# A change to a kernel

A Trainium2 kernel in Tile for eight cores. Each change is traced through the code before it is run; then its result is given, and at the end why.

## The inputs

From the reference program:

~~~python
kernel_name = 'mk_sandwich_d1_jaxref_r2_320b6b'
~~~

The reference program's inputs, by name, type and shape, before any split over the cores:

~~~text
L0_attn_x: bfloat16 [8, 1024, 512]
L0_attn_Wq: bfloat16 [512, 512]
L0_attn_bq: bfloat16 [512]
L0_attn_Wk: bfloat16 [512, 512]
L0_attn_bk: bfloat16 [512]
L0_attn_Wv: bfloat16 [512, 512]
L0_attn_bv: bfloat16 [512]
L0_attn_Wo: bfloat16 [512, 512]
L0_attn_bo: bfloat16 [512]
L0_ffn_weight: bfloat16 [512, 512]
~~~

## The kernel

This version passes the check below.

~~~python
import ml_dtypes
import numpy as np
import concourse.bass as bass
import concourse.tile as tile
from concourse import mybir
from concourse.libnrt import (
    PhysicalAddress,
    get_dma_mask_from_physical,
    logical_to_physical_core_id,
)
DT = mybir.dt
A = mybir.AluOpType
AF = mybir.ActivationFunctionType
AX = mybir.AxisListType
F32, BF, FP = DT.float32, DT.bfloat16, DT.float16
D, T, NT, NH = 512, 1024, 8, 16
EPS = 1e-5
QS = float(1.0 / np.sqrt(32.0))
MAGIC = 1536.0
def input_shard_spec():
    return {"L0_attn_x": (("core_a", "core_b", "hbm"), None, None)}
def _hadamard():
    h = np.array([[1.0]])
    while h.shape[0] < D:
        h = np.block([[h, h], [h, -h]])
    return h
def _bf_consts():
    ident = np.eye(128)
    had = _hadamard().reshape(4, 128, D).transpose(1, 0, 2).reshape(128, 4 * D)
    sel = np.zeros((128, 128))
    sel[0:2, :] = 1.0
    p, q = np.arange(128)[:, None], np.arange(64)[None, :]
    even = np.where(p < 64, (p <= q), True).astype(np.float64)
    first = np.where(p < 64, (p <= q), False).astype(np.float64)
    odd = np.where(p >= 64, (p - 64 <= q), True).astype(np.float64)
    m0 = np.concatenate([first, odd] + [even, odd] * 3, axis=1)
    m1 = np.concatenate([even, odd] * 4, axis=1)
    return np.concatenate([ident, sel, m0, m1, had], axis=1).astype(ml_dtypes.bfloat16)
def _f_consts():
    p = np.arange(128, dtype=np.float64)
    c = np.zeros((128, 8), np.float32)
    c[:, 0] = np.where(p < 64, p - 32, p - 160)
    c[:, 1] = p - 96
    c[:, 2] = EPS
    c[:, 3] = -MAGIC
    c[:, 4] = np.log(1e-5 * np.sqrt(512.0))
    c[:, 5] = MAGIC
    return c
def kernel(tc: tile.TileContext, ins: dict, outs: list) -> None:
    nc = tc.nc
    v, g_, a, pe, sp = nc.vector, nc.gpsimd, nc.scalar, nc.tensor, nc.sync
    out = outs[0]
    x = ins["L0_attn_x"][0].rearrange("(t p) d -> p t d", p=128)
    cb = nc.inline_tensor(_bf_consts(), name="cbf")
    cf = nc.inline_tensor(_f_consts(), name="cf32")
    with (
        tc.tile_pool(name="w", bufs=1) as w,
        tc.tile_pool(name="k", bufs=3) as k,
        tc.tile_pool(name="pss", bufs=2, space=bass.MemoryType.PSUM) as pss,
        tc.tile_pool(name="psm", bufs=4, space=bass.MemoryType.PSUM) as psm,
    ):
        def ps(shape, dt=F32, name="m"):
            return psm.tile(shape, dt, name=name, tag="m")
        recv = [w.tile([128, 7, D], BF, name=f"recv{t}") for t in range(NT)]
        res = [w.tile([128, D], BF, name=f"res{t}") for t in range(NT)]
        with tc.collective(
            replica_groups=[list(range(8))], shared_outs=[r[:] for r in recv], sems=NT
        ) as cc:
            a.preload_act_table_set("natural_log_exp_and_others")
            cbt = w.tile([128, 256 + 1024 + 4 * D], BF, name="cbt")
            cft = w.tile([128, 8], F32, name="cft")
            xs = [w.tile([128, 2, D], BF, name=f"x{i}") for i in range(4)]
            W = {n: k.tile([128, 4, D], BF, name="W" + n, tag="Wn", bufs=4) for n in "qkvof"}
            dram = {n: ins[f] for n, f in dict(q="L0_attn_Wq", k="L0_attn_Wk", v="L0_attn_Wv", o="L0_attn_Wo", f="L0_ffn_weight").items()}
            bcol = {n: w.tile([128, 4], BF, name="b" + n) for n in "qkv"}
            bo0 = w.tile([128, D], BF, name="bo0")
            def wload(n, eng):
                eng.dma_start(out=W[n][:], in_=dram[n].rearrange("(a p) i -> p a i", p=128))
            sp.dma_start(out=xs[0][:], in_=x[:, 0:2, :])
            a.dma_start(out=cbt[:, 0:256], in_=cb[:, 0:256])
            wload("q", sp)
            a.dma_start(out=cft[:], in_=cf[:, :])
            sp.dma_start(out=xs[1][:], in_=x[:, 2:4, :])
            wload("k", sp)
            wload("v", sp)
            sp.dma_start(out=xs[2][:], in_=x[:, 4:6, :])
            sp.dma_start(out=xs[3][:], in_=x[:, 6:8, :])
            for n in "qkv":
                sp.dma_start(out=bcol[n][:], in_=ins["L0_attn_b" + n].rearrange("(c p) -> p c", p=128))
            sp.dma_start(out=cbt[:, 256:], in_=cb[:, 256:])
            wload("o", sp)
            wload("f", sp)
            g_.memset(bo0[:], 0.0)
            sp.dma_start(out=bo0[0:1, :], in_=ins["L0_attn_bo"][None, :])
            identb = cbt[:, 0:128]
            sel = cbt[:, 128:256]
            msk = [cbt[:, 256:768], cbt[:, 768:1280]]
            had = cbt[:, 1280:].rearrange("p (c d) -> p c d", c=4)
            identh = w.tile([128, 128], FP, name="identh")
            v.tensor_copy(identh[:], identb)
            bE, bO, cEps, cNM, cLF, cM = (cft[:, i : i + 1] for i in range(6))
            WT = {n: w.tile([128, 4, D], BF if n in "qkvf" else FP, name="WT" + n) for n in "qkvof"}
            def wtrans(src, c2, name):
                p_ = ps([128, 2, D], BF, name="wtp")
                for j in range(2):
                    for o in range(4):
                        pe.transpose(p_[:, j, o * 128 : o * 128 + 128], src[:, o, (2 * c2 + j) * 128 : (2 * c2 + j) * 128 + 128], identb)
                return p_
            def wprep(n, engs):
                for c2 in range(2):
                    p_ = wtrans(W[n], c2, n)
                    if engs[c2] == "a":
                        a.copy(WT[n][:, 2 * c2 : 2 * c2 + 2, :], p_[:])
                    else:
                        v.tensor_copy(WT[n][:, 2 * c2 : 2 * c2 + 2, :], p_[:])
            def center(n, src):
                st = k.tile([128, 4, 6], F32, name="cst")
                mv = k.tile([128, 4, 2], F32, name="cmv")
                for c2 in range(2):
                    p_ = wtrans(src, c2, n)
                    for j in range(2):
                        c = 2 * c2 + j
                        v.bn_stats(st[:, c, :], p_[:, j, :])
                        v.bn_aggr(mv[:, c, :], st[:, c, :])
                        v.tensor_scalar(WT[n][:, c, :], p_[:, j, :], mv[:, c, 0:1], None, A.subtract)
            mv = w.tile([128, NT, 2], F32, name="mv1")
            lnv = w.tile([128, NT], F32, name="lnv")
            r1 = w.tile([128, NT], F32, name="r1")
            lnr1 = w.tile([128, NT], F32, name="lnr1")
            sgx = w.tile([128, NT], F32, name="sgx")
            e1 = w.tile([128, NT], F32, name="e1")
            xn = [w.tile([128, D], FP, name=f"xn{t}") for t in range(NT)]
            xT = [w.tile([128, 4, 512], FP, name=f"xT{h}") for h in range(2)]
            def ln1(i):
                sl = slice(2 * i, 2 * i + 2)
                for t in (2 * i, 2 * i + 1):
                    st = k.tile([128, 6], F32, name="st1")
                    v.bn_stats(st[:], xs[i][:, t % 2, :])
                    v.bn_aggr(mv[:, t, :], st[:])
                a.activation(lnv[:, sl], mv[:, sl, 1], AF.Ln, bias=cEps)
                a.activation(r1[:, sl], lnv[:, sl], AF.Exp, scale=-0.5)
                for t in (2 * i, 2 * i + 1):
                    v.tensor_scalar(xn[t][:], xs[i][:, t % 2, :], mv[:, t, 0:1], r1[:, t : t + 1], A.subtract, A.mult)
                    p_ = ps([128, 4, 128], FP, name="xtp")
                    for c in range(4):
                        pe.transpose(p_[:, c, :], xn[t][:, c * 128 : c * 128 + 128], identh[:])
                    dst = xT[t // 4][:, :, (t % 4) * 128 : (t % 4) * 128 + 128]
                    if t % 2:
                        v.tensor_copy(dst, p_[:])
                    else:
                        a.copy(dst, p_[:])
                a.activation(sgx[:, sl], lnv[:, sl], AF.Exp, scale=0.5)
                g_.tensor_scalar(lnr1[:, sl], lnv[:, sl], -0.5, None, A.mult)
                g_.tensor_tensor(e1[:, sl], r1[:, sl], r1[:, sl], A.mult)
                g_.tensor_scalar(e1[:, sl], e1[:, sl], EPS, None, A.mult)
            bqs = w.tile([128, 4], F32, name="bqs")
            bkf = w.tile([128, 4], F32, name="bkf")
            QT = [[w.tile([128, 512], FP, name=f"QT{g}{h}") for h in range(2)] for g in range(4)]
            KT = [[w.tile([128, 4, 128], FP, name=f"KT{g}{h}") for h in range(2)] for g in range(4)]
            KR = [[w.tile([128, 4, 128], FP, name=f"KR{g}{h}") for h in range(2)] for g in range(4)]
            V1 = [w.tile([128, NH, 33], FP, name=f"V1{t}") for t in range(NT)]
            V2 = [w.tile([128, NH, 33], FP, name=f"V2{t}") for t in range(NT)]
            def biases():
                v.tensor_scalar(bqs[:], bcol["q"][:], QS, None, A.mult)
                v.tensor_copy(bkf[:], bcol["k"][:])
                for t in range(NT):
                    g_.memset(V1[t][:, :, 32:33], 1.0)
                g_.memset(V2[0][64:128, :, :], 0.0)
                for g in range(4):
                    g_.memset(KR[g][0][:, 0, 64:128], 0.0)
            def qk(g, h):
                q_ = ps([128, 512])
                for c in range(4):
                    pe.matmul(q_[:], WT["q"][:, c, g * 128 : g * 128 + 128], xT[h][:, c, :], start=c == 0, stop=c == 3)
                a.activation(QT[g][h][:], q_[:], AF.Identity, bias=bqs[:, g : g + 1], scale=QS)
                k_ = ps([128, 4, 128])
                for c in range(4):
                    pe.matmul(k_[:].rearrange("p a b -> p (a b)"), WT["k"][:, c, g * 128 : g * 128 + 128], xT[h][:, c, :], start=c == 0, stop=c == 3)
                a.activation(KT[g][h][:], k_[:], AF.Identity, bias=bkf[:, g : g + 1])
                v.tensor_copy(KR[g][h][:, :, 0:64], KT[g][h][:, :, 0:64])
                v.tensor_copy(KR[g][h][:, 1:4, 64:128], KT[g][h][:, 0:3, 64:128])
                if h == 1:
                    v.tensor_copy(KR[g][1][:, 0, 64:128], KT[g][0][:, 3, 64:128])
            def vproj(t):
                p_ = ps([128, 512])
                for c in range(4):
                    pe.matmul(p_[:], xT[t // 4][:, c, (t % 4) * 128 : (t % 4) * 128 + 128], WT["v"][:, c, :], start=c == 0, stop=c == 3)
                v.tensor_copy(V1[t][:, :, 0:32], p_[:].rearrange("p (h d) -> p h d", h=NH))
                v.tensor_copy(V2[t][0:64, :, :], V1[t][0:64, :, :])
                if t + 1 < NT:
                    v.tensor_copy(V2[t + 1][64:128, :, :], V1[t][64:128, :, :])
            On = [w.tile([128, 4, D], FP, name=f"On{h}") for h in range(2)]
            def att(g, h, pr):
                s = pss.tile([128, 2, 4, 2, 64], F32, name="s")
                for i in range(2):
                    r = slice(32 * (2 * pr + i), 32 * (2 * pr + i) + 32)
                    for qb in range(8):
                        kk = KT if qb % 2 else KR
                        pe.matmul(s[:, i, qb // 2, qb % 2, :], kk[g][h][r, qb // 2, :], QT[g][h][r, qb * 64 : qb * 64 + 64], start=True, stop=True)
                P = k.tile([128, 2, 4, 2, 64], BF, name="P")
                a.activation(P[:, :, :, 0, :], s[:, :, :, 0, :], AF.Exp, bias=bE)
                a.activation(P[:, :, :, 1, :], s[:, :, :, 1, :], AF.Exp, bias=bO)
                Pf = P[:].rearrange("p i m e q -> p i (m e q)")
                eng = g_ if pr == 0 else v
                eng.tensor_tensor(Pf, Pf, msk[h].unsqueeze(1).broadcast_to([128, 2, 512]), A.mult)
                o = ps([128, 4, 2, 33])
                for qb in range(8):
                    for i in range(2):
                        hd = 4 * g + 2 * pr + i
                        m = 4 * h + qb // 2
                        vv = V1 if qb % 2 else V2
                        e = qb % 2
                        pe.matmul(o[64 * e : 64 * e + 64, qb // 2, i, :], P[:, i, qb // 2, e, :], vv[m][:, hd, :], start=True, stop=True)
                rd = k.tile([128, 4, 2], F32, name="rd")
                v.reciprocal(rd[:], o[:, :, :, 32])
                h0 = (4 * g + 2 * pr) * 32
                dst = On[h][:, :, h0 : h0 + 64].rearrange("p t (i d) -> p t i d", i=2)
                v.tensor_tensor(dst, o[:, :, :, 0:32], rd[:].unsqueeze(3).broadcast_to([128, 4, 2, 32]), A.mult)
            brow = w.tile([128, D], FP, name="brow")
            def bias_row():
                bvb = k.tile([128, 4, 128], BF, name="bvb", tag="u", bufs=2)
                v.tensor_copy(bvb[:], bcol["v"][:].unsqueeze(2).broadcast_to([128, 4, 128]))
                p_ = ps([128, D])
                for c in range(4):
                    pe.matmul(p_[:], bvb[:, c, :], WT["o"][:, c, :], start=c == 0, stop=False)
                pe.matmul(p_[:], sel, bo0[:], start=False, stop=True)
                st = k.tile([128, 6], F32, name="stb")
                m_ = k.tile([128, 2], F32, name="mvb")
                v.bn_stats(st[:], p_[:])
                v.bn_aggr(m_[:], st[:])
                full = w.tile([128, D], F32, name="bfull")
                hi = k.tile([128, D], FP, name="bhi", tag="u", bufs=2)
                v.tensor_scalar(full[:], p_[:], m_[:, 0:1], None, A.subtract)
                v.tensor_copy(hi[:], full[:])
                v.tensor_tensor(brow[:], full[:], hi[:], A.subtract)
                v.tensor_copy(brow[0:1, :], hi[0:1, :])
            def tern():
                sc = w.tile([128, 4], F32, name="sc")
                th = w.tile([128, 4], F32, name="th")
                nth = w.tile([128, 4], F32, name="nth")
                tt = k.tile([128, 4, D], BF, name="tt", tag="Wn", bufs=4)
                v.tensor_reduce(sc[:], W["f"][:], AX.X, A.add, apply_absolute_value=True)
                v.tensor_scalar(sc[:], sc[:], 1.0 / D, 1e-5, A.mult, A.max)
                v.tensor_scalar(th[:], sc[:], 0.5, None, A.mult)
                v.tensor_scalar(nth[:], sc[:], -0.5, None, A.mult)
                for o in range(4):
                    u = k.tile([128, D], BF, name="u", tag="u", bufs=2)
                    v.tensor_scalar(u[:], W["f"][:, o, :], nth[:, o : o + 1], sc[:, o : o + 1], A.is_lt, A.mult)
                    v.tensor_scalar(tt[:, o, :], W["f"][:, o, :], th[:, o : o + 1], sc[:, o : o + 1], A.is_gt, A.mult)
                    v.tensor_tensor(tt[:, o, :], tt[:, o, :], u[:], A.subtract)
                center("f", tt)
            def tail(t):
                h, tl = t // 4, t % 4
                p_ = ps([128, 4, 128], FP, name="otp")
                for c in range(4):
                    pe.transpose(p_[:, c, :], On[h][:, tl, c * 128 : c * 128 + 128], identh[:])
                OT = k.tile([128, 4, 128], FP, name="OT", tag="T3", bufs=4)
                a.copy(OT[:], p_[:])
                y = ps([128, D])
                pe.matmul(y[:], sel, brow[:], start=True, stop=False)
                for c in range(4):
                    pe.matmul(y[:], OT[:, c, :], WT["o"][:, c, :], start=False, stop=c == 3)
                junk = k.tile([128, D], BF, name="junk", tag="junk", bufs=2)
                s1 = k.tile([128, 8], F32, name="s1")
                a.activation(junk[:], y[:], AF.Square, accum_out=s1[:, 0:1])
                a.activation(s1[:, 1:2], s1[:, 0:1], AF.Ln, bias=cEps, scale=1.0 / D)
                a.activation(s1[:, 2:3], s1[:, 1:2], AF.Exp, bias=lnr1[:, t : t + 1], scale=-0.5)
                xm = k.tile([128, D], FP, name="xm")
                v.scalar_tensor_tensor(xm[:], y[:], s1[:, 2:3], xn[t][:], A.mult, A.add)
                p_ = ps([128, 4, 128], FP, name="xmp")
                for c in range(4):
                    pe.transpose(p_[:, c, :], xm[:, c * 128 : c * 128 + 128], identh[:])
                xmT = k.tile([128, 4, 128], FP, name="xmT", tag="T3", bufs=4)
                v.tensor_copy(xmT[:], p_[:])
                junk2 = k.tile([128, D], BF, name="junk2", tag="junk", bufs=2)
                a.activation(junk2[:], xm[:], AF.Square, accum_out=s1[:, 3:4])
                w_ = k.tile([128, 8], F32, name="w_")
                v.tensor_scalar(w_[:, 0:1], s1[:, 3:4], 1.0 / D, e1[:, t : t + 1], A.mult, A.add)
                a.activation(s1[:, 4:5], w_[:, 0:1], AF.Ln)
                a.activation(s1[:, 5:6], s1[:, 4:5], AF.Exp, bias=cLF, scale=0.5)
                xh = ps([128, D])
                for c in range(4):
                    pe.matmul(xh[:], xmT[:, c, :], had[:, c, :], start=c == 0, stop=c == 3)
                v.tensor_reduce(w_[:, 1:2], xh[:], AX.X, A.max, apply_absolute_value=True)
                v.tensor_scalar(w_[:, 2:3], w_[:, 1:2], s1[:, 5:6], 1.0 / 7.0, A.max, A.mult)
                v.reciprocal(w_[:, 3:4], w_[:, 2:3])
                qm = k.tile([128, D], FP, name="qm")
                v.tensor_scalar(qm[:], xh[:], w_[:, 3:4], MAGIC, A.mult, A.add)
                v.tensor_scalar(w_[:, 4:5], w_[:, 3:4], w_[:, 3:4], EPS * D, A.mult, A.mult)
                v.tensor_scalar(w_[:, 5:6], w_[:, 4:5], w_[:, 0:1], None, A.mult)
                x1 = k.tile([128, D], FP, name="x1")
                v.tensor_scalar(x1[:], xm[:], sgx[:, t : t + 1], mv[:, t, 0:1], A.mult, A.add)
                p_ = ps([128, 4, 128], FP, name="qp")
                for c in range(4):
                    pe.transpose(p_[:, c, :], qm[:, c * 128 : c * 128 + 128], identh[:])
                qT = k.tile([128, 4, 128], FP, name="qT", tag="T3", bufs=4)
                v.tensor_scalar(qT[:], p_[:], -MAGIC, 7.0, A.add, A.min)
                f = ps([128, D])
                for c in range(4):
                    pe.matmul(f[:], qT[:, c, :], WT["f"][:, c, :], start=c == 0, stop=c == 3)
                junk3 = k.tile([128, D], BF, name="junk3", tag="junk", bufs=2)
                a.activation(junk3[:], f[:], AF.Square, accum_out=s1[:, 6:7])
                s2 = k.tile([128, 2], F32, name="s2")
                a.activation(s2[:, 0:1], s1[:, 6:7], AF.Ln, bias=w_[:, 5:6], scale=1.0 / D)
                a.activation(s2[:, 1:2], s2[:, 0:1], AF.Exp, scale=-0.5)
                v.scalar_tensor_tensor(res[t][:], f[:], s2[:, 1:2], x1[:], A.mult, A.add)
            wprep("q", "av")
            ln1(0)
            ln1(1)
            wprep("k", "av")
            biases()
            for g in range(4):
                qk(g, 0)
            wprep("v", "av")
            for t in range(4):
                vproj(t)
            ln1(2)
            ln1(3)
            for g in range(4):
                for pr in range(2):
                    att(g, 0, pr)
            for g in range(4):
                qk(g, 1)
            for t in range(4, 8):
                vproj(t)
            center("o", W["o"])
            bias_row()
            for g in range(4):
                for pr in range(2):
                    att(g, 1, pr)
            tern()
            for t in range(NT):
                tail(t)
            def routes(arm):
                lg = arm.logical
                base = lg - lg % 8
                phys = [logical_to_physical_core_id(base + r, arm.node_id_4) for r in range(8)]
                return lg % 8, phys
            for arm in tc.SwitchCoreId([mybir.EngineType.Pool, mybir.EngineType.SP], n=256):
                rank, phys = routes(arm)
                if rank:
                    root = PhysicalAddress.from_phys(phys[0], node_id=arm.node_id_4)
                    mask = get_dma_mask_from_physical(phys[rank], phys[0])
                    for t in range(NT):
                        cc.remote_dma(
                            recv[t][:, rank - 1, :],
                            res[t][:],
                            remote_sem=cc.sems[t],
                            pid=root.pnc,
                            routing_id=root.rid,
                            dma_engine_mask=mask,
                        )
                else:
                    cc.wait_entry_barrier(synchronizes=[r[:] for r in recv])
                    inc = sum(get_dma_mask_from_physical(phys[r], phys[0]).bit_count() for r in range(1, 8))
                    for t in range(NT):
                        sp.dma_start(out=out[0, t * 128 : t * 128 + 128, :], in_=res[t][:])
                        cc.wait_inc(cc.sems[t], inc, acquire=[recv[t][:]])
                        sp.dma_start(
                            out=out[1:8, t * 128 : t * 128 + 128, :].rearrange("r p d -> p r d"),
                            in_=recv[t][:],
                        )
~~~

## The check

Each version is built for the chip and then run in the instruction-level simulator with its race detector on. The run must end, and the outputs must be finite and agree with the reference within bounds. A version can fail by a data race, a semaphore race, a deadlock, NaN or inf, wrong values, a read of memory that it has not written, or a refusal by the build. The simulator fills memory that was never written with NaN and refuses most reads of bytes that still belong to an earlier tile. Tile gives a tile its slot at its first write; tiles of one tag take their slots in the order in which the code first writes them, while other ready work may be reordered; a deadlock over slots is found when the kernel is built. The race detector takes semaphore waits and drains, with what follows from them, as order. Queue order serves between TensorE's matmuls and transposes, except in the row-tile case below; on another engine it does not order a compute instruction's write after an earlier compute instruction's read, whatever the distance. It also counts as data races, when nothing orders them, two engines on one PSUM bank and 32-partition quadrant, reads included; two matmuls from different row tiles of one tiling mode into one bank and quadrant; and two Pool instructions in which different Q7 cores both read or both write the same 16 partitions, the cores being counted from each operand's start partition. A wait on an engine's compute instruction covers its earlier compute instructions. Most reads of SBUF or PSUM bytes last written under another tensor's name are refused, padding included.

## Change 1, to the kernel above

~~~diff
--- before.py
+++ after.py
@@ -56,20 +56,19 @@
     with (
         tc.tile_pool(name="w", bufs=1) as w,
         tc.tile_pool(name="k", bufs=3) as k,
-        tc.tile_pool(name="pss", bufs=2, space=bass.MemoryType.PSUM) as pss,
-        tc.tile_pool(name="psm", bufs=4, space=bass.MemoryType.PSUM) as psm,
+        tc.tile_pool(name="pss", bufs=3, space=bass.MemoryType.PSUM) as pss,
+        tc.tile_pool(name="psm", bufs=5, space=bass.MemoryType.PSUM) as psm,
     ):
         def ps(shape, dt=F32, name="m"):
             return psm.tile(shape, dt, name=name, tag="m")
         recv = [w.tile([128, 7, D], BF, name=f"recv{t}") for t in range(NT)]
-        res = [w.tile([128, D], BF, name=f"res{t}") for t in range(NT)]
         with tc.collective(
             replica_groups=[list(range(8))], shared_outs=[r[:] for r in recv], sems=NT
         ) as cc:
             a.preload_act_table_set("natural_log_exp_and_others")
             cbt = w.tile([128, 256 + 1024 + 4 * D], BF, name="cbt")
             cft = w.tile([128, 8], F32, name="cft")
-            xs = [w.tile([128, 2, D], BF, name=f"x{i}") for i in range(4)]
+            xs = [w.tile([128, 2, D], BF, name=f"x{i}", tag="xr", bufs=4) for i in range(4)]
             W = {n: k.tile([128, 4, D], BF, name="W" + n, tag="Wn", bufs=4) for n in "qkvof"}
             dram = {n: ins[f] for n, f in dict(q="L0_attn_Wq", k="L0_attn_Wk", v="L0_attn_Wv", o="L0_attn_Wo", f="L0_ffn_weight").items()}
             bcol = {n: w.tile([128, 4], BF, name="b" + n) for n in "qkv"}
@@ -113,16 +112,21 @@
                         a.copy(WT[n][:, 2 * c2 : 2 * c2 + 2, :], p_[:])
                     else:
                         v.tensor_copy(WT[n][:, 2 * c2 : 2 * c2 + 2, :], p_[:])
+            negc = w.tile([128, D], BF, name="negc")
+            g_.memset(negc[:], -1.0 / D)
             def center(n, src):
-                st = k.tile([128, 4, 6], F32, name="cst")
-                mv = k.tile([128, 4, 2], F32, name="cmv")
-                for c2 in range(2):
-                    p_ = wtrans(src, c2, n)
-                    for j in range(2):
-                        c = 2 * c2 + j
-                        v.bn_stats(st[:, c, :], p_[:, j, :])
-                        v.bn_aggr(mv[:, c, :], st[:, c, :])
-                        v.tensor_scalar(WT[n][:, c, :], p_[:, j, :], mv[:, c, 0:1], None, A.subtract)
+                sm = k.tile([128, D], FP, name="sm", tag="sm", bufs=2)
+                g_.tensor_tensor(sm[:], src[:, 0, :], src[:, 1, :], A.add)
+                g_.tensor_tensor(sm[:], sm[:], src[:, 2, :], A.add)
+                g_.tensor_tensor(sm[:], sm[:], src[:, 3, :], A.add)
+                for c in range(4):
+                    p_ = ps([128, D])
+                    pe.matmul(p_[:], sm[:, c * 128 : c * 128 + 128], negc[:], start=True, stop=False)
+                    for o in range(4):
+                        pe.matmul(p_[:, o * 128 : o * 128 + 128], src[:, o, c * 128 : c * 128 + 128], identb, start=False, stop=o == 3)
+                    a.copy(WT[n][:, c, :], p_[:])
+                    if c < 3:
+                        yield
             mv = w.tile([128, NT, 2], F32, name="mv1")
             lnv = w.tile([128, NT], F32, name="lnv")
             r1 = w.tile([128, NT], F32, name="r1")
@@ -145,10 +149,7 @@
                     for c in range(4):
                         pe.transpose(p_[:, c, :], xn[t][:, c * 128 : c * 128 + 128], identh[:])
                     dst = xT[t // 4][:, :, (t % 4) * 128 : (t % 4) * 128 + 128]
-                    if t % 2:
-                        v.tensor_copy(dst, p_[:])
-                    else:
-                        a.copy(dst, p_[:])
+                    v.tensor_copy(dst, p_[:])
                 a.activation(sgx[:, sl], lnv[:, sl], AF.Exp, scale=0.5)
                 g_.tensor_scalar(lnr1[:, sl], lnv[:, sl], -0.5, None, A.mult)
                 g_.tensor_tensor(e1[:, sl], r1[:, sl], r1[:, sl], A.mult)
@@ -185,24 +186,28 @@
                 p_ = ps([128, 512])
                 for c in range(4):
                     pe.matmul(p_[:], xT[t // 4][:, c, (t % 4) * 128 : (t % 4) * 128 + 128], WT["v"][:, c, :], start=c == 0, stop=c == 3)
-                v.tensor_copy(V1[t][:, :, 0:32], p_[:].rearrange("p (h d) -> p h d", h=NH))
+                a.copy(V1[t][:, :, 0:32], p_[:].rearrange("p (h d) -> p h d", h=NH))
                 v.tensor_copy(V2[t][0:64, :, :], V1[t][0:64, :, :])
                 if t + 1 < NT:
                     v.tensor_copy(V2[t + 1][64:128, :, :], V1[t][64:128, :, :])
             On = [w.tile([128, 4, D], FP, name=f"On{h}") for h in range(2)]
             def att(g, h, pr):
-                s = pss.tile([128, 2, 4, 2, 64], F32, name="s")
+                P = k.tile([128, 2, 4, 2, 64], BF, name="P")
+                ss = []
                 for i in range(2):
+                    s = pss.tile([128, 4, 2, 64], F32, name="s")
                     r = slice(32 * (2 * pr + i), 32 * (2 * pr + i) + 32)
                     for qb in range(8):
                         kk = KT if qb % 2 else KR
-                        pe.matmul(s[:, i, qb // 2, qb % 2, :], kk[g][h][r, qb // 2, :], QT[g][h][r, qb * 64 : qb * 64 + 64], start=True, stop=True)
-                P = k.tile([128, 2, 4, 2, 64], BF, name="P")
-                a.activation(P[:, :, :, 0, :], s[:, :, :, 0, :], AF.Exp, bias=bE)
-                a.activation(P[:, :, :, 1, :], s[:, :, :, 1, :], AF.Exp, bias=bO)
+                        pe.matmul(s[:, qb // 2, qb % 2, :], kk[g][h][r, qb // 2, :], QT[g][h][r, qb * 64 : qb * 64 + 64], start=True, stop=True)
+                    ss.append(s)
+                for i in range(2):
+                    a.activation(P[:, i, :, 0, :], ss[i][:, :, 0, :], AF.Exp, bias=bE)
+                    a.activation(P[:, i, :, 1, :], ss[i][:, :, 1, :], AF.Exp, bias=bO)
                 Pf = P[:].rearrange("p i m e q -> p i (m e q)")
                 eng = g_ if pr == 0 else v
                 eng.tensor_tensor(Pf, Pf, msk[h].unsqueeze(1).broadcast_to([128, 2, 512]), A.mult)
+                yield
                 o = ps([128, 4, 2, 33])
                 for qb in range(8):
                     for i in range(2):
@@ -245,39 +250,48 @@
                 v.tensor_scalar(nth[:], sc[:], -0.5, None, A.mult)
                 for o in range(4):
                     u = k.tile([128, D], BF, name="u", tag="u", bufs=2)
-                    v.tensor_scalar(u[:], W["f"][:, o, :], nth[:, o : o + 1], sc[:, o : o + 1], A.is_lt, A.mult)
-                    v.tensor_scalar(tt[:, o, :], W["f"][:, o, :], th[:, o : o + 1], sc[:, o : o + 1], A.is_gt, A.mult)
-                    v.tensor_tensor(tt[:, o, :], tt[:, o, :], u[:], A.subtract)
-                center("f", tt)
+                    g_.tensor_scalar(u[:], W["f"][:, o, :], nth[:, o : o + 1], sc[:, o : o + 1], A.is_lt, A.mult)
+                    g_.tensor_scalar(tt[:, o, :], W["f"][:, o, :], th[:, o : o + 1], sc[:, o : o + 1], A.is_gt, A.mult)
+                    g_.tensor_tensor(tt[:, o, :], tt[:, o, :], u[:], A.subtract)
+                yield
+                yield from center("f", tt)
+            resp = {}
+            def res(t):
+                if t // 2 not in resp:
+                    resp[t // 2] = w.tile([128, 2, D], BF, name=f"res{t // 2}", tag="xr", bufs=4)
+                return resp[t // 2][:, t % 2, :]
             def tail(t):
                 h, tl = t // 4, t % 4
                 p_ = ps([128, 4, 128], FP, name="otp")
                 for c in range(4):
                     pe.transpose(p_[:, c, :], On[h][:, tl, c * 128 : c * 128 + 128], identh[:])
-                OT = k.tile([128, 4, 128], FP, name="OT", tag="T3", bufs=4)
-                a.copy(OT[:], p_[:])
+                OT = k.tile([128, 4, 128], FP, name="OT", tag="T3", bufs=6)
+                v.tensor_copy(OT[:], p_[:])
+                yield
                 y = ps([128, D])
                 pe.matmul(y[:], sel, brow[:], start=True, stop=False)
                 for c in range(4):
                     pe.matmul(y[:], OT[:, c, :], WT["o"][:, c, :], start=False, stop=c == 3)
                 junk = k.tile([128, D], BF, name="junk", tag="junk", bufs=2)
-                s1 = k.tile([128, 8], F32, name="s1")
+                s1 = k.tile([128, 8], F32, name="s1", bufs=8)
                 a.activation(junk[:], y[:], AF.Square, accum_out=s1[:, 0:1])
                 a.activation(s1[:, 1:2], s1[:, 0:1], AF.Ln, bias=cEps, scale=1.0 / D)
                 a.activation(s1[:, 2:3], s1[:, 1:2], AF.Exp, bias=lnr1[:, t : t + 1], scale=-0.5)
-                xm = k.tile([128, D], FP, name="xm")
+                xm = k.tile([128, D], FP, name="xm", bufs=6)
                 v.scalar_tensor_tensor(xm[:], y[:], s1[:, 2:3], xn[t][:], A.mult, A.add)
+                yield
                 p_ = ps([128, 4, 128], FP, name="xmp")
                 for c in range(4):
                     pe.transpose(p_[:, c, :], xm[:, c * 128 : c * 128 + 128], identh[:])
-                xmT = k.tile([128, 4, 128], FP, name="xmT", tag="T3", bufs=4)
+                xmT = k.tile([128, 4, 128], FP, name="xmT", tag="T3", bufs=6)
                 v.tensor_copy(xmT[:], p_[:])
                 junk2 = k.tile([128, D], BF, name="junk2", tag="junk", bufs=2)
                 a.activation(junk2[:], xm[:], AF.Square, accum_out=s1[:, 3:4])
-                w_ = k.tile([128, 8], F32, name="w_")
+                w_ = k.tile([128, 8], F32, name="w_", bufs=8)
                 v.tensor_scalar(w_[:, 0:1], s1[:, 3:4], 1.0 / D, e1[:, t : t + 1], A.mult, A.add)
                 a.activation(s1[:, 4:5], w_[:, 0:1], AF.Ln)
                 a.activation(s1[:, 5:6], s1[:, 4:5], AF.Exp, bias=cLF, scale=0.5)
+                yield
                 xh = ps([128, D])
                 for c in range(4):
                     pe.matmul(xh[:], xmT[:, c, :], had[:, c, :], start=c == 0, stop=c == 3)
@@ -288,13 +302,15 @@
                 v.tensor_scalar(qm[:], xh[:], w_[:, 3:4], MAGIC, A.mult, A.add)
                 v.tensor_scalar(w_[:, 4:5], w_[:, 3:4], w_[:, 3:4], EPS * D, A.mult, A.mult)
                 v.tensor_scalar(w_[:, 5:6], w_[:, 4:5], w_[:, 0:1], None, A.mult)
+                yield
                 x1 = k.tile([128, D], FP, name="x1")
-                v.tensor_scalar(x1[:], xm[:], sgx[:, t : t + 1], mv[:, t, 0:1], A.mult, A.add)
+                a.activation(x1[:], xm[:], AF.Identity, bias=mv[:, t, 0:1], scale=sgx[:, t : t + 1])
                 p_ = ps([128, 4, 128], FP, name="qp")
                 for c in range(4):
                     pe.transpose(p_[:, c, :], qm[:, c * 128 : c * 128 + 128], identh[:])
-                qT = k.tile([128, 4, 128], FP, name="qT", tag="T3", bufs=4)
+                qT = k.tile([128, 4, 128], FP, name="qT", tag="T3", bufs=6)
                 v.tensor_scalar(qT[:], p_[:], -MAGIC, 7.0, A.add, A.min)
+                yield
                 f = ps([128, D])
                 for c in range(4):
                     pe.matmul(f[:], qT[:, c, :], WT["f"][:, c, :], start=c == 0, stop=c == 3)
@@ -303,7 +319,14 @@
                 s2 = k.tile([128, 2], F32, name="s2")
                 a.activation(s2[:, 0:1], s1[:, 6:7], AF.Ln, bias=w_[:, 5:6], scale=1.0 / D)
                 a.activation(s2[:, 1:2], s2[:, 0:1], AF.Exp, scale=-0.5)
-                v.scalar_tensor_tensor(res[t][:], f[:], s2[:, 1:2], x1[:], A.mult, A.add)
+                v.scalar_tensor_tensor(res(t), f[:], s2[:, 1:2], x1[:], A.mult, A.add)
+            def run(gens):
+                for x_ in list(gens):
+                    if next(x_, "end") == "end":
+                        gens.remove(x_)
+            def drain(gens):
+                while gens:
+                    run(gens)
             wprep("q", "av")
             ln1(0)
             ln1(1)
@@ -316,21 +339,35 @@
                 vproj(t)
             ln1(2)
             ln1(3)
+            live = []
             for g in range(4):
                 for pr in range(2):
-                    att(g, 0, pr)
-            for g in range(4):
+                    live.append(att(g, 0, pr))
+                    run(live)
                 qk(g, 1)
+                if g == 1:
+                    live.append(center("o", W["o"]))
+                if g == 2:
+                    live.append(tern())
             for t in range(4, 8):
                 vproj(t)
-            center("o", W["o"])
+                run(live)
+            drain(live)
             bias_row()
-            for g in range(4):
-                for pr in range(2):
-                    att(g, 1, pr)
-            tern()
-            for t in range(NT):
-                tail(t)
+            units = [(g, pr) for g in range(4) for pr in range(2)]
+            started = 0
+            for step in range(40):
+                if step < 8:
+                    live.append(att(*units[step][:1], 1, units[step][1]))
+                if step % 2 == 0 and step < 8 and started < 4:
+                    live.append(tail(started))
+                    started += 1
+                if step >= 9 and started < 8:
+                    live.append(tail(started))
+                    started += 1
+                run(live)
+                if not live:
+                    break
             def routes(arm):
                 lg = arm.logical
                 base = lg - lg % 8
@@ -344,7 +381,7 @@
                     for t in range(NT):
                         cc.remote_dma(
                             recv[t][:, rank - 1, :],
-                            res[t][:],
+                            res(t),
                             remote_sem=cc.sems[t],
                             pid=root.pnc,
                             routing_id=root.rid,
@@ -354,7 +391,7 @@
                     cc.wait_entry_barrier(synchronizes=[r[:] for r in recv])
                     inc = sum(get_dma_mask_from_physical(phys[r], phys[0]).bit_count() for r in range(1, 8))
                     for t in range(NT):
-                        sp.dma_start(out=out[0, t * 128 : t * 128 + 128, :], in_=res[t][:])
+                        sp.dma_start(out=out[0, t * 128 : t * 128 + 128, :], in_=res(t))
                         cc.wait_inc(cc.sems[t], inc, acquire=[recv[t][:]])
                         sp.dma_start(
                             out=out[1:8, t * 128 : t * 128 + 128, :].rearrange("r p d -> p r d"),
~~~

### Trace

1. Hunks in order.
- Pools: pss goes from 2 to 3 bufs, psm from 4 to 5; the `res` list leaves; `xs` takes tag "xr", bufs=4.
- `negc` and a generator `center` with `sm` replace the bn_stats centring.
- `ln1`: the even copy moves from ScalarE to VectorE.
- `vproj`: the V1 copy moves to ScalarE.
- `att`: one `s` tile per head, four Exps, a yield.
- `tern`: compares go to Pool; it becomes a generator. `res(t)` makes paired tiles in "xr".
- `tail`: five yields; T3 to 6, xm to 6, s1 and w_ to 8; OT copy on VectorE; x1 on ScalarE.
- `run`/`drain` and the schedule loop; the DMA sources become `res(t)`.

2. PSUM space. `s` was [128,2,4,2,64] fp32 = 4096 B, two banks, times 2 = 4 banks, plus 4 for "m". Now `s` is [128,4,2,64] = 2048 B, one bank, times 3, plus 5 of "m" = 8 banks. It fits exactly.

3. SBUF space. The old total is near the 208 KiB that the Trainium skill gives as usable on its SBUF page, so the delta matters in bytes. Removed: res 8×1024 = 8192, cst 3×96 = 288, cmv 3×32 = 96; 8576 in all. Added: negc 1024, sm 2×1024, T3 2×1024, xm 3×1024, s1 5×32, w_ 5×32; 8512 in all. `xs` keeps 4×2048. Net −64 B, all in multiples of 32.

4. Does the new `center` compute the same matrix? `sm` is the sum of the four 128-row blocks of `src`. `pe.matmul(p_[:], sm[:, c*128...], negc[:], start=True, stop=False)` gives out[m, n] = Σp sm[p, m]·(−1/512), the negated mean over all 512 output rows for input m. −1/512 is exact in bf16. Then four matmuls of `src[:, o, ...]` against `identb`, start=False, add src transposed in columns o·128..+127. The first matmul covers all 512 columns and all 128 partitions, so its bits are set across the bank, and by the Trainium skill's PSUM page the others accumulate. Only o==3 carries stop, and that page says the stop flag has no effect of its own. `sm` in fp16 costs about 2^-11 of a small mean. fp16 against bf16 operands already occurs at `qT` with `WT["f"]`. `g_.memset(negc[:], -1.0 / D)` precedes every read.

5. Pool operands: `src`, `sm`, `u`, `tt`, `nth`, `sc` all lie in SBUF and start at partition 0, so each core stays on its own 16 partitions. Whether Pool accepts is_lt with two [P,1] scalars is not stated by the Trainium skill; both scalars are fp32, and no printed line refuses it. Some risk stays here.

6. `att` slots. Unit n writes s tiles 2n and 2n+1. Unit 0 takes slots 0,1; unit 1 takes 2,0; the reuse of 0 waits for unit 0's two Exps on it, which stand earlier in the code. Heads i=0 and i=1 use different row tiles: could they share a bank? They are separate one-bank tiles, and a reused bank is reached only through an Exp that followed the earlier matmuls. Shapes: `ss[i][:, :, 0, :]` is [128,4,64], as is `P[:, i, :, 0, :]`. All of P is written before the mask multiply.

7. P across the yield, bufs=3. `run` walks a copy of the list from oldest: att(n−1) finishes, then att(n) starts, so two P at most are live. `o` is made and consumed within one segment. `next(x_, "end") == "end"` compares None on a yield, so removal happens only at the end.

8. First schedule loop. g=1: center("o") is appended and first runs at g=2; tern is appended after qk(2,1) and first runs at g=3. tt is the sixth "Wn" tile and needs k's slot, freed by wprep("k"). W["f"] needs q's slot, freed by wprep("q"). `sm` has two tiles in two slots. `u` and then bvb, hi share "u": each u is read within tern's first segment, and `drain(live)` precedes `bias_row()`. WT["o"], WT["f"] and On[0] are therefore complete in code before any tail or bias_row reads them.

9. Second loop. Steps 0, 2, 4, 6 start tails 0–3; steps 9–12 start tails 4–7. att(3,1,1) is appended at step 7, writes P there and On[1] at step 8. Does tail(4) read On[1] too early? `if step >= 9` puts it after step 8. Each tail takes six segments: tail 0 in steps 0–5, tail 3 in 6–11, tail 4 in 9–14, tail 7 in 12–17. At step 8 tails 2 and 3 are still live, so `break` does not fire early; at step 17 the list empties, inside 40.

10. Slots of tails. Up to four overlap (tails 3–6 at step 11, 4–7 at 12–14). T3: each tail holds one at a time (OT segments 0–1, xmT 2–3, qT 4–5): four, with the older tail reading first; 6 slots. xm lives segments 1–4: four at step 13, against 6. s1 and w_ have a slot per tail. qm spans segments 3–4 and x1 spans 4–5: two each against 3. s2, junk and every "m" tile close within a segment. In code order each allocation finds a slot whose readers came earlier, so no cycle forms.

11. The "xr" reuse. xs[0..3] are read only in ln1: bn_stats and the xn tensor_scalar. res0's first write is in tail 0's last segment, step 5, long after ln1(3). Could a DMA read a half that still carries x? `res(t)` returns `[:, t % 2, :]`, and each half is written in full by tail t's `scalar_tensor_tensor` before the remote DMA or the SP store of that half. There are exactly four res tiles for four slots, so none is displaced under a DMA. The APs stay [128, 512] bf16.

12. Moved engines. `a.activation(x1, xm, AF.Identity, bias=mv, scale=sgx)` computes sgx·xm + mv, the old formula; the Trainium skill's ScalarE page allows [128,1] pointers for both. Identity is already used in `qk`. `a.copy` of fp32 PSUM into fp16 V1 is a legal ScalarE read; column 32 is memset in `biases`, and VectorE copies V1 to V2 afterwards. The VectorE copies of OT and xT have one PSUM input each.

13. Weighing. No lost wait appears: semaphores come from tile accesses, and `cc.wait_inc` and `inc` are unchanged. The riskiest new access is the remote DMA from "xr" bytes that earlier held x, closed by `v.scalar_tensor_tensor(res(t), ...)`, which fills exactly that half. What remains open is the Pool compare form in tern and the accumulation group. The forecast is that the version passes.

Verdict before the run: it passes the check (chance of passing: 77 in 100).

### Result

The version passed the check.

## Why change 1 passed

A near version deadlocked:

~~~text
concourse.bass_interp.DeadlockException: Deadlock detected!
Tile s1_1796 (needed by I-1797, InstActivation from kernel.py::277) is waiting for a slot of tag 's1' (without tag= or offset=, a tile's tag is its name) of pool 'k' (bufs=3); all of that tag's slots are held by s1_1653, s1_1697, s1_1742.
If the tiles on a line above must be live at the same time, raise bufs= for their tag or give some of them another tag.
Core 0, ins I-1798, InstActivation from kernel.py::278 deadlocked waiting for instruction I-1797, InstActivation from kernel.py::277 to complete in instruction I-1798
[cut]
~~~

From that version to this one:

~~~diff
--- before.py
+++ after.py
@@ -124,5 +124,5 @@
                     pe.matmul(p_[:], sm[:, c * 128 : c * 128 + 128], negc[:], start=True, stop=False)
                     for o in range(4):
-                        pe.matmul(p_[:, o * 128 : o * 128 + 128], src[:, o, c * 128 : c * 128 + 128], identb, start=False, stop=True)
+                        pe.matmul(p_[:, o * 128 : o * 128 + 128], src[:, o, c * 128 : c * 128 + 128], identb, start=False, stop=o == 3)
                     a.copy(WT[n][:, c, :], p_[:])
                     if c < 3:
@@ -274,9 +274,9 @@
                     pe.matmul(y[:], OT[:, c, :], WT["o"][:, c, :], start=False, stop=c == 3)
                 junk = k.tile([128, D], BF, name="junk", tag="junk", bufs=2)
-                s1 = k.tile([128, 8], F32, name="s1")
+                s1 = k.tile([128, 8], F32, name="s1", bufs=8)
                 a.activation(junk[:], y[:], AF.Square, accum_out=s1[:, 0:1])
                 a.activation(s1[:, 1:2], s1[:, 0:1], AF.Ln, bias=cEps, scale=1.0 / D)
                 a.activation(s1[:, 2:3], s1[:, 1:2], AF.Exp, bias=lnr1[:, t : t + 1], scale=-0.5)
-                xm = k.tile([128, D], FP, name="xm")
+                xm = k.tile([128, D], FP, name="xm", bufs=6)
                 v.scalar_tensor_tensor(xm[:], y[:], s1[:, 2:3], xn[t][:], A.mult, A.add)
                 yield
@@ -288,5 +288,5 @@
                 junk2 = k.tile([128, D], BF, name="junk2", tag="junk", bufs=2)
                 a.activation(junk2[:], xm[:], AF.Square, accum_out=s1[:, 3:4])
-                w_ = k.tile([128, 8], F32, name="w_")
+                w_ = k.tile([128, 8], F32, name="w_", bufs=8)
                 v.tensor_scalar(w_[:, 0:1], s1[:, 3:4], 1.0 / D, e1[:, t : t + 1], A.mult, A.add)
                 a.activation(s1[:, 4:5], w_[:, 0:1], AF.Ln)
~~~

The closest risk is the tag `s1`. Each tail first writes it in its second segment (`accum_out=s1[:, 0:1]`) and last reads it in its sixth (`s1[:, 6:7]`). Tails 4 to 7 start at steps 9, 10, 11 and 12, so their `s1` tiles span steps 10–14, 11–15, 12–16 and 13–17. At step 13 tail 7 writes a fourth tile, while tail 4's last accesses are written only at step 14. `s1 = k.tile([128, 8], F32, name="s1", bufs=8)` gives each tail its own slot.

The near version omits `bufs=8` and takes the pool's 3. Its message says that `s1_1796` waits for a slot held by `s1_1653`, `s1_1697` and `s1_1742`: likely tail 7 waiting for tails 4, 5 and 6. The release needs tail 4's `junk3` activation, which is written later and first writes a tile of the tag `junk`, whose order puts it after the `junk` of the waiting activation. The message supplies the rule: tiles live at the same time need as many slots.

The raised `bufs` of `xm` and `w_` in the same diff are not shown to be needed. In code order tail 4's last read of each comes before tail 7's first write, at steps 13 and 14. With 3 slots for those two alone: not run.

On a chip. No chip run of this version is shown, and a pass in the simulator leaves that open.

The trace in hindsight. The forecast was right. Step 10 decided it: "s1 and w_ have a slot per tail" closes the one place that the near version shows breaking, and its overlaps recount correctly (tails 3–6 at step 11, 4–7 at steps 12–14). It did not work out that three `s1` slots fall short at step 13. Step 13 instead named the reuse of "xr" as the riskiest access, which is also closed. The byte totals 8576 and 8512 recount, as do the eight PSUM banks. The pass settles, for the checker, the doubts about Pool compares in `tern` (step 5) and the accumulation group in `center` (step 4).

To carry over. When tile code is split into interleaved generators, run the schedule by hand for each tag from first write to last read, in code order within a step. Compare the number live when a new tile is first written with that tag's `bufs`.
